# A change to a kernel

A Trainium2 kernel in raw Bass. Each change is traced through the code before it is run; then its result is given, and at the end why.

## The inputs

From the reference program:

~~~python
kernel_name = 'mk_gnn_resnorm_d4_gnn_r8_03eb74'
~~~

The reference program's inputs, by name, type and shape:

~~~text
x: float32 [1250, 1024]
src: int32 [21250]
dst: int32 [21250]
edge_type_8: int32 [21250]
L0_gnn_W: float32 [1024, 1024]
L0_gnn_b: float32 [1024]
L1_gnn_W_self0: float32 [1024, 1024]
L1_gnn_W_neigh0: float32 [1024, 1024]
L1_gnn_b0: float32 [1024]
L1_gnn_W_self1: float32 [1024, 1024]
L1_gnn_W_neigh1: float32 [1024, 1024]
L1_gnn_b1: float32 [1024]
L2_gnn_rms_w: float32 [1024]
L2_gnn_W_down: float32 [1024, 256]
L2_gnn_Wl: float32 [256, 256]
L2_gnn_Wr: float32 [256, 256]
L2_gnn_att: float32 [4, 64]
L2_gnn_W_up: float32 [256, 1024]
L3_gnn_weight: float32 [8, 1024, 1024]
L3_gnn_root: float32 [1024, 1024]
L3_gnn_bias: float32 [1024]
L3_gnn_w_gate: float32 [2048, 1024]
L3_gnn_b_gate: float32 [1024]
~~~

## The kernel

This version passes the check below. Parts that the changes do not touch are left out, as marked.

~~~python
from contextlib import ExitStack
import concourse.bass as bass
from concourse import mybir
F32 = mybir.dt.float32
F32R = mybir.dt.float32r
F16 = mybir.dt.float16
I32 = mybir.dt.int32
ALU = mybir.AluOpType
ACT = mybir.ActivationFunctionType
AX = mybir.AxisListType
N = 1250
D = 1024
NT = 10
EP = 125
ET = 170
NREL = 8
ROWS = [128] * 9 + [98]
HW = [640, 610]
HC = [[(0, 384), (384, 256)], [(0, 384), (384, 226)]]
CH = [(0, 418), (418, 416), (834, 416)]
TPAD = 1280
RPAD = 10240
LN_EPS = 1e-5
RMS_EPS = 1e-6
NEG = -3.0e38
XS = 1024.0
# ... lines 27 to 32 left out
class Queue:
# ... lines 34 to 36 left out
    def wait(self, tok):
        sem, v = tok
        if v > self.seen.get(sem, 0):
            self.seen[sem] = v
            self.items.append(lambda e: e.wait_ge(sem.h, v))
    def put(self, fn, deps, sem, k):
        last = {}
        for s, v in deps:
            last[s] = max(v, last.get(s, 0))
        for t in last.items():
            self.wait(t)
        if sem is None:
            self.items.append(fn)
            return None
        sem.n += k
        self.items.append(lambda e: fn(e).then_inc(sem.h, k))
        return (sem, sem.n)
# ... lines 54 to 56 left out
def program(nc, x, xt, src, dst, ety, w0, b0, ws0, wn0, bb0, ws1, wn1, bb1, rmsw, wdown, wl, wr, att, wup,
            wrel, root, bias, wgate, bgate, out):
    ctx = ExitStack()
    with ctx:
        def sem(name):
            return Sem(ctx.enter_context(nc.semaphore(name)))
        def at(name, shape, dt, kb):
            return nc.alloc_sbuf_tensor_at(name, shape, dt, offset=BASE + int(kb * KB))
        def dram(name, shape):
            return nc.dram_tensor(name, shape, F32, kind="Internal").ap()
        T0 = [dram(f"T0_{i}", (TPAD, N)) for i in range(3)]
        TR = dram("TR", (RPAD, N))
        EM = dram("EM", (TPAD, N * 4))
        X1 = dram("X1", (N, D))
        X2 = dram("X2", (N, D))
        HD = dram("HD", (N, D))
        ZD = dram("ZD", (N, D))
        XL = dram("XL", (N, 256))
        XR = dram("XR", (N, 256))
        PE, DV, AC, PL, SP = Queue(), Queue(), Queue(), Queue(), Queue()
        P, V, A, G = sem("P"), sem("V"), sem("A"), sem("G")
        dmas = []
        def dsem(name):
            s = sem(name)
            dmas.append(s)
            return s
        def pe(fn, *deps):
            return PE.put(fn, deps, P, 1)
        def dv(fn, *deps, chain=True):
            if chain:
                DV.wait((V, V.n))
            return DV.put(fn, deps, V, 1)
        def ac(fn, *deps):
            return AC.put(fn, deps, A, 1)
        def pl(fn, *deps):
            return PL.put(fn, deps, G, 1)
        def dma(q, s, o, i, *deps, scattered=False):
            return q.put(lambda e: e.dma_start(o, i, allow_slow_non_contiguous=scattered), deps, s, 16)
        def barrier(also=()):
            for q in (PE, DV, AC, SP):
                for s in (P, V, A, *bar_dmas, *also):
                    q.wait((s, s.n))
        banks = [ctx.enter_context(nc.psum_tensor(f"ps{i}", [128, 512], F32)) for i in range(8)]
        free = [[] for _ in range(8)]
        turn = [0]
        def bank(n=8):
            b = turn[0] % n
            turn[0] += 1
            return b, banks[b]
        def mm(b, ap, pairs, *deps):
            for t in (*free[b], *deps):
                PE.wait(t)
            n = len(pairs)
            for q, (l, r) in enumerate(pairs):
                f = (lambda e, l=l, r=r, q=q: e.matmul(ap, l, r, start=(q == 0), stop=(q == n - 1)))
                tok = PE.put(f, (), P if q == n - 1 else None, 1)
            return tok
        ident = at("ident", [128, 128], F32, 0)
        lmask = at("lmask", [128, 128], F32, 0.5)
        zero = at("zero", [128, 250], F32, 1)
        neg = at("neg", [128, 250], F32, 2)
        bc = at("bc", [128, D], F32, 3)
# ... lines 119 to 125 left out
        tt = [at(f"tt{i}", [128, 256], F32, 11.75 + i) for i in range(5)]
# ... lines 127 to 136 left out
        dinv = at("dinv", [128, 10], F32, 18.09375)
        rms = at("rms", [128, 10], F32, 18.15625)
        t10 = at("t10", [128, 10], F32, 18.21875)
        mvb = at("mvb", [128, NT, 2], F32, 18.28125)
        rsd = at("rsd", [128, NT], F32, 18.375)
        vpe = at("vpe", [128, NT], F32, 18.4375)
        nmr = at("nmr", [128, NT], F32, 18.5)
        stb = at("stb", [128, NT, 4, 6], F32, 18.5625)
        O = 19.5
        g_zero = pl(lambda e: e.memset(zero[:, :], 0.0))
        g_neg = pl(lambda e: e.memset(neg[:, :], NEG))
# ... lines 148 to 154 left out
        pl(lambda e: e.iota(trash_i[:, 1:2], pattern=[[0, 1]], base=NREL * N * N, channel_multiplier=1))
        g_const = pl(lambda e: e.memset(onesf[:, :], 1.0))
        def fill(s, table, value, r0, r1, *deps):
            n = (r1 - r0) // 128 * (table.shape[1] // 250)
            return dma(SP, s, table[r0:r1, :].rearrange("(p a) (b f) -> p (a b) f", p=128, f=250),
                       value[:, None, :].broadcast_to([128, n, 250]), *deps)
        s_e = dsem("s_e")
# ... lines 162 to 178 stand in the diff
        dv(lambda e: e.tensor_copy(onesr[:, :], onesf[:, :]), chain=False)
        dv(lambda e: e.scalar_tensor_tensor(out=key[:, 0, :], in0=ef[:, 1, :], scalar=float(N), in1=ef[:, 0, :],
                                            op0=ALU.mult, op1=ALU.add))
        dv(lambda e: e.scalar_tensor_tensor(out=key[:, 1, :], in0=ef[:, 2, :], scalar=float(N), in1=ef[:, 0, :],
                                            op0=ALU.mult, op1=ALU.add))
        t_key = dv(lambda e: e.scalar_tensor_tensor(out=key[:, 1, :], in0=key[:, 1, :], scalar=float(N),
                                                    in1=ef[:, 1, :], op0=ALU.mult, op1=ALU.add))
        t_adr = {}
        def dedupe(w, t0, n):
            for g in range(t0, t0 + n, 4):
                ts = list(range(g, min(g + 4, t0 + n)))
                b, ps = bank()
                for t in free[b]:
                    PE.wait(t)
# ... lines 193 to 195 left out
                for m, t in enumerate(ts):
                    pv = ps[0:EP, 125 * m:125 * m + 125]
                    dv(lambda e, pv=pv, t=t: e.tensor_scalar(
                        out=eqj[:, 0, :], in0=pv, scalar1=key[:, w, t:t + 1], scalar2=0.0, op0=ALU.is_equal,
                        op1=ALU.add, accum_out=cnt[:, w, t:t + 1]), tok)
                    last = dv(lambda e, pv=pv, t=t: e.scalar_tensor_tensor(
# ... lines 202 to 207 stand in the diff
                                         scalar2=-1.0, op0=ALU.subtract, op1=ALU.mult))
            dv(lambda e: e.tensor_tensor(ef[:, w, s], ef[:, w, s], dup[:, w, s], ALU.mult))
            tok = dv(lambda e: e.tensor_tensor(adr[:, w, s], ef[:, w, s], key[:, w, s], ALU.add))
# ... lines 211 to 217 stand in the diff
                out=flat, out_offset=bass.IndirectOffsetOnAxis(ap=adr[:, w, t:t + 1], axis=0),
# ... lines 219 to 231 stand in the diff
                b, ps = bank()
                tok = mm(b, ps[0:r, :], [(xin[:, k, 128 * i:128 * i + r], wt[:, k, 512 * j:512 * j + 512])
                                         for k in range(8)], t_w0)
# ... lines 235 to 264 stand in the diff
            scatter(s_tr, TR, 1, t, RPAD * N - 1, t_z1, (s_tr, s_tr.n), t_adr[1, t])
        t_tr = (s_tr, s_tr.n)
        pv = psd[:, 0:20].rearrange("p (i c) -> p i c", c=2)
        dv(lambda e: e.tensor_copy(deg[:, 0:9], pv[:, 0:9, 0]), t_d)
        free[bd] = [dv(lambda e: e.tensor_copy(deg[0:98, 9:10], pv[0:98, 9:10, 0]))]
        def rsqrt(y, v, t, deps=()):
            s = ac(lambda e: e.activation(y, v, ACT.Sqrt), (V, V.n), *deps)
            dv(lambda e: e.reciprocal(y, y), s)
            dv(lambda e: e.tensor_tensor(t, v, y, ALU.mult))
            dv(lambda e: e.tensor_tensor(t, t, y, ALU.mult))
            dv(lambda e: e.tensor_scalar(out=t, in0=t, scalar1=-0.5, scalar2=1.5, op0=ALU.mult, op1=ALU.add))
            return dv(lambda e: e.tensor_tensor(y, y, t, ALU.mult))
        def stats(i, j, v, deps):
            return dv(lambda e: e.bn_stats(stb[0:ROWS[i], i, j, :], v), *deps, chain=False)
        def aggregate(i, n):
            r = ROWS[i]
            return dv(lambda e: e.bn_aggr(mvb[0:r, i, :], stb[0:r, i, 0:n, :].rearrange("p a b -> p (a b)")))
        def rstd(i0, i1):
            dv(lambda e: e.tensor_scalar(out=vpe[:, i0:i1], in0=mvb[:, i0:i1, 1], scalar1=LN_EPS, scalar2=None, op0=ALU.add))
            rsqrt(rsd[:, i0:i1], vpe[:, i0:i1], nmr[:, i0:i1])
            return dv(lambda e: e.scalar_tensor_tensor(out=nmr[:, i0:i1], in0=mvb[:, i0:i1, 0], scalar=-1.0,
                                                       in1=rsd[:, i0:i1], op0=ALU.mult, op1=ALU.mult))
# ... lines 287 to 290 left out
        for i in range(NT):
            r = ROWS[i]
            t1 = ac(lambda e, i=i, r=r: e.mul(yhi[0:r, i, :], yraw[0:r, i, :], dis[0:r, i:i + 1]), t_dis)
            t_y.append(dv(lambda e, i=i, r=r: e.scalar_tensor_tensor(
                out=ylo[0:r, i, :], in0=yraw[0:r, i, :], scalar=dis[0:r, i:i + 1], in1=yhi[0:r, i, :].bitcast(F32),
                op0=ALU.mult, op1=ALU.subtract), t1, chain=False))
        dv(lambda e: e.tensor_scalar(out=dinv[:, 0:9], in0=dinv[:, 0:9], scalar1=1.0, scalar2=None, op0=ALU.max))
        dv(lambda e: e.tensor_scalar(out=dinv[0:98, 9:10], in0=dinv[0:98, 9:10], scalar1=1.0, scalar2=None, op0=ALU.max))
        dv(lambda e: e.reciprocal(dinv[:, 0:9], dinv[:, 0:9]))
        dv(lambda e: e.reciprocal(dinv[0:98, 9:10], dinv[0:98, 9:10]))
        xT = at("xT", [128, 8, N], F32, O)
# ... lines 302 to 308 stand in the diff
            r = ROWS[i]
            for h in range(2):
                b, ps = bank()
                for t in (*free[b], *deps):
                    PE.wait(t)
                for m in range(4):
                    k = 4 * h + m
                    f = (lambda e, k=k, m=m, ps=ps: e.transpose(
                        ps[:, 128 * m:128 * m + r], tile[0:r, 128 * k:128 * k + 128], ident[0:r, 0:r]))
                    tok = PE.put(f, (), P if m == 3 else None, 1)
                pv = ps[:, :].rearrange("p (m c) -> p m c", m=4)[:, :, 0:r]
                s = (slice(None), slice(4 * h, 4 * h + 4), slice(128 * i, 128 * i + r))
                if split:
                    t = ac(lambda e, pv=pv, s=s: e.activation(xth[s], pv, ACT.Copy), tok)
                    free[b] = [dv(lambda e, pv=pv, s=s: e.tensor_tensor(xtl[s], pv, xth[s].bitcast(F32), ALU.subtract),
                                  t, chain=False)]
# ... lines 325 to 353 stand in the diff
        for i in range(NT):
            r, a = ROWS[i], i % 4
            t_x = dma(SP, s_xr[a], zt[a][0:r, :], x[128 * i:128 * i + r, :], *used[a])
            for j in range(2):
                b, ps = bank()
                c = slice(512 * j, 512 * j + 512)
# ... lines 360 to 363 left out
                    op0=ALU.mult, op1=ALU.add), tok, t_x, chain=False)]
                stats(i, j, zt[a][0:r, c], free[b])
            aggregate(i, 2)
            t_rs = rstd(i, i + 1)
            t_n[i] = ac(lambda e, i=i, r=r, a=a: e.activation(
                zt[a][0:r, :], zt[a][0:r, :], ACT.Identity, scale=rsd[0:r, i:i + 1], bias=nmr[0:r, i:i + 1]), t_rs)
# ... lines 370 to 390 stand in the diff
        wp = [at(f"wp{i}", [128, 8, 128], F32, O + 179.5 + 4 * i) for i in range(2)]
# ... lines 392 to 399 stand in the diff
            for m in range(2):
                a = wturn[0] % 2
                wturn[0] += 1
                t0 = dma(SP, s_wp[a], wp[a][:, :, :], w[2 * q + m], *wp_used[a])
                c = slice(128 * m, 128 * m + 128)
                t1 = ac(lambda e, a=a, c=c: e.activation(wb[n][:, 0, :, c], wp[a][:, :, :], ACT.Copy), t0, *wb_used[n])
                t2 = dv(lambda e, a=a, c=c: e.tensor_tensor(wb[n][:, 1, :, c], wp[a][:, :, :],
                                                            wb[n][:, 0, :, c].bitcast(F32), ALU.subtract), t1, chain=False)
                wp_used[a] = [t2]
            return t2
        def three(i, n):
# ... lines 411 to 483 stand in the diff
        xlx = at("xlx", [128, NT, 4, 65], F32, O + 150)
        xrn = at("xrn", [128, NT, 256], F32, O + 160.25)
        atb = at("atb", [128, 256], F32, O + 171)
# ... lines 487 to 532 stand in the diff
            b, ps = bank()
# ... lines 534 to 542 stand in the diff
        def logits(z, tmp, tgt, m, xa, xb, *deps):
            pr = z.shape[0]
            dv(lambda e: e.tensor_tensor(z, xa, xb, ALU.add), *deps, chain=False)
            dv(lambda e: e.scalar_tensor_tensor(out=tmp.rearrange("p m f -> p (m f)"), in0=z.rearrange("p m f -> p (m f)"),
                                                scalar=0.2, in1=z.rearrange("p m f -> p (m f)"), op0=ALU.mult,
                                                op1=ALU.max))
# ... lines 549 to 553 left out
        s_ed = dsem("s_ed")
# ... lines 555 to 563 left out
        s_g = [dsem(f"s_g{i}") for i in range(2)]
        s_sc = dsem("s_sc")
        t_ee = {}
        used = [[], []]
# ... lines 568 to 573 left out
        for t in range(ET):
# ... lines 575 to 580 left out
            if m == NB - 1:
                last = logits(gl[a][:, :, :], gr[a][:, :, :],
# ... lines 583 to 588 left out
                put_logits(t - LAG)
        for t in range(ET - LAG, ET):
            put_logits(t)
        t_sc = (s_sc, s_sc.n)
        for k in range(NT):
            rk = ROWS[k]
# ... lines 595 to 601 stand in the diff
        NPT = 11
        pt = [at(f"pt{i}", [128, 4, 128], F32, O + 128 + 2 * i) for i in range(NPT)]
        gn = at("gn", [128, NT, 256], F32, O + 160.25)
        gT = at("gT", [128, 2, N], F32, O + 170.25)
        wu = at("wu", [128, 2, D], F32, O + 180.25)
        mx = at("mx", [128, 2, 4], F32, O + 69.5)
        rd = at("rd", [128, 2, 4], F32, O + 69.5625)
        s_eb = [dsem(f"s_eb{i}") for i in range(2)]
        t_wu = dma(SP, s_wd, wu[:, :, :], wup.rearrange("(k p) n -> p k n", p=128))
        t_exp, t_eb, eb_used, t_max = {}, {}, [[], []], {}
        pt_used = [[] for _ in range(NPT)]
        pb_used = [[] for _ in range(6)]
        pturn = [0]
        parts_of, t_sum, t_gn = {}, {}, {}
        def load_logits(i):
# ... lines 617 to 631 stand in the diff
            r, s = ROWS[i], (4 * i + h) % 6
            parts_of[i, h] = []
            for g in range(3):
                ks = list(range(4 * g, min(4 * g + 4, NT)))
                b, ps = bank(6)
                for t in (*free[b], t_exp[i, h]):
                    PE.wait(t)
# ... lines 639 to 644 left out
                for kk, rk in ([(ks, 128)] if g < 2 else [(ks[0:1], 128), (ks[1:2], 98)]):
                    m0 = kk[0] - ks[0]
                    pv = ps[0:rk, :].rearrange("p (m c) -> p m c", m=4)[:, m0:m0 + len(kk), 0:r]
                    last = dv(lambda e, n=n, kk=kk, rk=rk, m0=m0, pv=pv: e.tensor_tensor(
# ... lines 649 to 654 left out
        def weighted_sum(i, h):
            r, b = ROWS[i], 6 + i % 2
            prs = parts_of[i, h]
            tok = mm(b, banks[b][0:r, 65 * h:65 * h + 65],
                     [(pt[n][0:ROWS[k], m, 0:r], xlx[0:ROWS[k], k, h, :]) for n, k, m, _ in prs], prs[-1][3])
            for n, _, _, _ in prs:
                pt_used[n] = [tok]
            t_sum[i] = tok
        def normalise(i):
            r, a, b = ROWS[i], i % 2, 6 + i % 2
            pv = banks[b][0:r, 0:260].rearrange("p (h c) -> p h c", h=4)
# ... lines 666 to 672 left out
        def turn_back(i):
            r = ROWS[i]
            b, ps = bank(6)
            for t in (*free[b], t_gn[i]):
                PE.wait(t)
            for k in range(2):
                f = (lambda e, k=k: e.transpose(
                    ps[:, 128 * k:128 * k + r], gn[0:r, i, 128 * k:128 * k + 128], ident[0:r, 0:r]))
                tok = PE.put(f, (), P if k == 1 else None, 1)
            free[b] = [ac(lambda e: e.activation(
# ... lines 683 to 689 stand in the diff
        for g, (i, h) in enumerate(heads):
            turn_over(i, h)
            if g + 2 < len(heads):
                i2, h2 = heads[g + 2]
# ... lines 694 to 707 stand in the diff
        t_gT = (A, A.n)
        z3 = [at(f"z3{i}", [128, D], F32, O + 4 * i) for i in range(NT)]
        s_2l = dsem("s_2l")
        t_2l = [dma(SP, s_2l, z3[i][0:ROWS[i], :], X2[128 * i:128 * i + ROWS[i], :], *eb_used[0],
                    *(eb_used[1] if i > 3 else ())) for i in range(NT)][-1]
        bar_dmas = [*s_eb, s_wd]
        barrier()
# ... lines 715 to 726 left out
        s_ar = [dsem(f"s_ar{i}") for i in range(4)]
        s_wq = [dsem(f"s_wq{i}") for i in range(3)]
        s_br = dsem("s_br")
# ... lines 730 to 735 left out
        def load_counts(n, k):
            (h, rel), q, rk = halves[n], (NT * n + k) % 4, ROWS[k]
            w = HW[h]
            t0 = dma(SP, s_ar[q], ar[q][0:rk, 0:w], TR[rel * N + 128 * k:rel * N + 128 * k + rk, 640 * h:640 * h + w],
# ... lines 740 to 765 left out
        for i in range(NT):
            r = ROWS[i]
            for j in range(2):
# ... lines 769 to 771 left out
                free[b] = [dv(lambda e, r=r, i=i, c=c, ps=ps: e.tensor_tensor(z3[i][0:r, c], ps[0:r, :], z3[i][0:r, c], ALU.add),
                              tok, t_2l, chain=False)]
# ... lines 774 to 776 left out
            if i in (4, 9):
                t_rs = rstd(i - 4, i + 1)
                for q in range(i - 4, i + 1):
                    r = ROWS[q]
                    t1 = ac(lambda e, r=r, q=q: e.activation(z3[q][0:r, :], z3[q][0:r, :], ACT.Identity,
# ... lines 782 to 859 left out
        on = [at(f"on{i}", [128, D], F32, O + 80 + 4 * i) for i in range(5)]
        s_out = dsem("s_out")
# ... lines 862 to 871 left out
        for h in range(2):
            tiles = [[5 * h, 5 * h + 1, 5 * h + 2], [5 * h + 3, 5 * h + 4]]
            for f in range(8):
                for c, (o0, cn) in enumerate(HC[h]):
                    b, ps = bank()
                    for t in free[b]:
                        PE.wait(t)
# ... lines 879 to 889 left out
            def gate(o, c, c0, o0, cn, b, ps, tok):
# ... lines 891 to 893 left out
                for t in free[bx]:
                    PE.wait(t)
# ... lines 896 to 899 left out
                t2 = dv(lambda e: e.scalar_tensor_tensor(
# ... lines 901 to 916 left out
            for m, i in enumerate(range(5 * h, 5 * h + 5)):
                r = ROWS[i]
                for j in range(2):
                    b, ps = bank()
                    for t in (*free[b], t_r):
                        PE.wait(t)
# ... lines 923 to 943 left out
        for s in dmas:
            SP.wait((s, s.n))
# ... lines 946 to 963 left out
        dv(lambda e, i=i: e.tensor_tensor(zg[0:r, i, :].rearrange("p (h d) -> p h d", h=4), xlx[0:r, i, :, 0:64],
                                          xrn[0:r, i, :].rearrange("p (h d) -> p h d", h=4), ALU.add), dep)
        dv(lambda e, i=i: e.scalar_tensor_tensor(out=zh[0:r, i, :], in0=zg[0:r, i, :], scalar=0.2, in1=zg[0:r, i, :],
                                                 op0=ALU.mult, op1=ALU.max))
        dv(lambda e, i=i: e.tensor_tensor(zg[0:r, i, :], zh[0:r, i, :], atb[0:r, :], ALU.mult))
# ... lines 969 to 975 left out
def kernel(**inputs):
# ... lines 977 to 981 left out
    for name in _INS:
# ... lines 983 to 990 left out
        args.append(nc.dram_tensor(f"in_{name}", a.shape, mybir.dt.from_np(a.dtype), kind="ExternalInput").ap())
    args.append(nc.dram_tensor("out_0", (N, D), F32, kind="ExternalOutput").ap())
# ... lines 993 to 995 left out
~~~

## The check

Each version is built for the chip and then run in the instruction-level simulator with its race detector on. The run must end, and the outputs must be finite and agree with the reference within bounds. A version can fail by a data race, a semaphore race, a deadlock, NaN or inf, wrong values, a read of memory that it has not written, or a refusal by the build. The simulator fills memory that was never written with NaN and refuses most reads of bytes that still belong to an earlier tile. The race detector takes semaphore waits and drains, with what follows from them, as order. Queue order serves between TensorE's matmuls and transposes, except in the row-tile case below; on another engine it does not order a compute instruction's write after an earlier compute instruction's read, whatever the distance. It also counts as data races, when nothing orders them, two engines on one PSUM bank and 32-partition quadrant, reads included; two matmuls from different row tiles of one tiling mode into one bank and quadrant; and two Pool instructions in which different Q7 cores both read or both write the same 16 partitions, the cores being counted from each operand's start partition. A wait on an engine's compute instruction covers its earlier compute instructions. Most reads of SBUF or PSUM bytes last written under another tensor's name are refused, padding included.

## Change 1, to the kernel above

~~~diff
--- before.py
+++ after.py
@@ -162,17 +162,19 @@
         for n, a in enumerate((src, dst, ety)):
             t_e = dma(SP, s_e, ei[:, n, :], a.rearrange("(p t) -> p t", t=ET))
         s_z0 = [dsem(f"s_z0{i}") for i in range(3)]
-        t_z0 = [fill(s_z0[i], T0[i], zero, 0, TPAD, g_zero) for i in range(3)]
+        t_z0 = []
+        for i in range(3):
+            t_z0.append(fill(s_z0[i], T0[i], zero, 0, TPAD, *(t_z0[-1:] or [g_zero])))
         s_w0 = dsem("s_w0")
-        xin = at("xin", [128, 8, N], F32, O + 80)
-        wt = at("wt", [128, 8, D], F32, O + 137)
-        dma(SP, s_w0, xin[:, :, :], xt)
+        wt = at("wt", [128, 8, D], F32, O + 40)
+        xin = at("xin", [128, 8, N], F32, O + 72)
+        dma(SP, s_w0, xin[:, :, :], xt, t_z0[2])
         t_w0 = dma(SP, s_w0, wt[:, :, :], w0)
         s_bc = dsem("s_bc")
         t_b = dma(SP, s_bc, bc[:, :], b0.rearrange("(a n) -> a n", a=1).broadcast_to([128, D]))
         s_z1 = dsem("s_z1")
-        for c in range(3):
-            fill(s_z1, TR, zero, 1280 * c, 1280 * c + 1280)
+        for c in range(4):
+            fill(s_z1, TR, zero, 1280 * c, 1280 * c + 1280, t_w0)
         t_ef = dv(lambda e: e.tensor_copy(ef[:, :, :], ei[:, :, :]), t_e)
         dv(lambda e: e.tensor_copy(trash[:, :], trash_i[:, :]), g_const, chain=False)
         dv(lambda e: e.tensor_copy(ident16[:, :], ident[:, :]), chain=False)
@@ -202,6 +204,7 @@
                         out=eqj[:, 1, :], in0=pv, scalar=key[:, w, t:t + 1], in1=lmask[0:EP, 0:125],
                         op0=ALU.is_equal, op1=ALU.mult, accum_out=dup[:, w, t:t + 1]))
                 free[b] = [last]
+                yield
             s = slice(t0, t0 + n)
             dv(lambda e: e.tensor_scalar(out=dup[:, w, s], in0=dup[:, w, s], scalar1=1.0, scalar2=None, op0=ALU.min))
             dv(lambda e: e.tensor_scalar(out=ef[:, w, s], in0=key[:, w, s], scalar1=trash[0:EP, w:w + 1],
@@ -211,7 +214,8 @@
             for t in range(t0, t0 + n):
                 t_adr[w, t] = tok
         for q in range(10):
-            dedupe(0, 17 * q, 17)
+            for _ in dedupe(0, 17 * q, 17):
+                pass
         def scatter(s, table, w, t, bound, *deps):
             flat = table.rearrange("a b -> (a b)").rearrange("(c d) -> c d", d=1)
             return PL.put(lambda e: e.indirect_dma_start(
@@ -219,13 +223,15 @@
                 in_=cnt[:, w, t:t + 1], in_offset=None, bounds_check=bound, oob_is_err=True, compute_op=ALU.add),
                 deps, s, 16)
         s_t0 = [dsem(f"s_t0{i}") for i in range(3)]
-        for t in range(ET):
-            s = s_t0[t % 3]
-            scatter(s, T0[t % 3], 0, t, TPAD * N - 1, t_z0[t % 3], (s, s.n), t_adr[0, t])
+        order = ([0] * 9 + [0, 1] * 9 + [1, 2, 0] * ET)[:ET]
+        for t, n in enumerate(order):
+            s = s_t0[n]
+            scatter(s, T0[n], 0, t, TPAD * N - 1, t_z0[n], (s, s.n), t_adr[0, t])
         t_t0 = [(s, s.n) for s in s_t0]
         bar_dmas = []
         yraw = at("yraw", [128, NT, D], F32, O)
         t_ones = dv(lambda e: e.memset(mvb[:, :, :], 1.0), chain=False)
+        more = (None for q in range(5) for _ in dedupe(1, 34 * q, 34))
         for i in range(NT):
             r = ROWS[i]
             for j in range(2):
@@ -235,30 +241,34 @@
                 free[b] = [dv(lambda e, i=i, j=j, r=r, ps=ps: e.tensor_tensor(
                     yraw[0:r, i, 512 * j:512 * j + 512], ps[0:r, :], bc[0:r, 512 * j:512 * j + 512], ALU.add),
                     tok, t_b, chain=False)]
-        for q in range(5):
-            dedupe(1, 34 * q, 34)
+                for _ in range(2):
+                    next(more, None)
+        for _ in more:
+            pass
         bp = at("bp", [128, NT, N], F32R, O + 137)
-        slab = [[at(f"slab{a}{i}", [128, N], F32, O + 40 + 5 * (3 * a + i)) for i in range(3)] for a in range(2)]
-        s_sl = [[dsem(f"s_sl{a}{i}") for i in range(3)] for a in range(2)]
-        used = [[], []]
+        slab = [at(f"slab{i}", [128, N], F32, O + 111.5 + 5 * i) for i in range(5)]
+        s_sl = [dsem(f"s_sl{i}") for i in range(5)]
+        used = [[] for _ in range(5)]
         bd, psd = bank()
         t_ones = dv(lambda e: e.memset(deg[:, :], 1.0))
         for k in range(NT):
-            r, a = ROWS[k], k % 2
-            toks = [dma(SP, s_sl[a][n], slab[a][n][0:r, :], T0[n][128 * k:128 * k + r, :], t_t0[n], *used[a])
-                    for n in range(3)]
-            t0 = dv(lambda e, a=a, r=r: e.tensor_tensor(slab[a][0][0:r, :], slab[a][0][0:r, :], slab[a][1][0:r, :], ALU.add),
-                    *toks, chain=False)
-            t1 = dv(lambda e, a=a, r=r, k=k: e.scalar_tensor_tensor(
-                out=bp[0:r, k, :], in0=slab[a][0][0:r, :], scalar=1.0, in1=slab[a][2][0:r, :], op0=ALU.mult, op1=ALU.add,
-                accum_out=dinv[0:r, k:k + 1]), t0, t_ones, chain=False)
-            used[a] = [t1]
+            r = ROWS[k]
+            sl = [(3 * k + n) % 5 for n in range(3)]
+            toks = [dma(SP, s_sl[a], slab[a][0:r, :], T0[n][128 * k:128 * k + r, :], t_t0[n], *used[a])
+                    for n, a in enumerate(sl)]
+            t0 = dv(lambda e, sl=sl, r=r: e.tensor_tensor(slab[sl[0]][0:r, :], slab[sl[0]][0:r, :], slab[sl[1]][0:r, :],
+                                                          ALU.add), *toks[0:2], chain=False)
+            t1 = dv(lambda e, sl=sl, r=r, k=k: e.scalar_tensor_tensor(
+                out=bp[0:r, k, :], in0=slab[sl[0]][0:r, :], scalar=1.0, in1=slab[sl[2]][0:r, :], op0=ALU.mult,
+                op1=ALU.add, accum_out=dinv[0:r, k:k + 1]), t0, toks[2], t_ones, chain=False)
+            used[sl[1]] = [t0]
+            used[sl[0]] = used[sl[2]] = [t1]
             t_bp = dv(lambda e, r=r, k=k: e.tensor_tensor(
                 bp[0:r, k, 128 * k:128 * k + r], bp[0:r, k, 128 * k:128 * k + r].bitcast(F32), ident[0:r, 0:r], ALU.add))
         for i in range(NT):
             t_d = mm(bd, psd[0:ROWS[i], 2 * i:2 * i + 2],
                      [(bp[0:ROWS[k], k, 128 * i:128 * i + ROWS[i]], onesr[0:ROWS[k], :]) for k in range(NT)], t_bp)
-        for c in range(3, 8):
+        for c in range(4, 8):
             t_z1 = fill(s_z1, TR, zero, 1280 * c, 1280 * c + 1280)
         s_tr = dsem("s_tr")
         for t in range(ET):
@@ -302,7 +312,7 @@
         xtl = at("xtl", [128, 8, N], F32R, O)
         xth = at("xth", [128, 8, N], F32R, O + 39.25)
         am = at("am", [128, NT, N], F32R, O + 78.5)
-        zt = [at(f"zt{i}", [128, D], F32, O + 121 + 4 * i) for i in range(4)]
+        zt = [at(f"zt{i}", [128, D], F32, kb) for i, kb in enumerate((3, 11.75, O + 128, O + 132))]
         s_xr = [dsem(f"s_xr{i}") for i in range(4)]
         s_xo = [dsem(f"s_xo{i}") for i in range(4)]
         def transpose_rows(i, tile, deps, split):
@@ -325,29 +335,31 @@
                 else:
                     free[b] = [ac(lambda e, pv=pv, s=s: e.activation(xT[s], pv, ACT.Copy), tok)]
             return tok
-        def turn_counts(k):
-            rk = ROWS[k]
+        def turn_counts(d):
+            r = ROWS[d]
             for g in range(3):
                 b, ps = bank()
-                ds = list(range(4 * g, min(4 * g + 4, NT)))
+                ks = list(range(4 * g, min(4 * g + 4, NT)))
                 for t in free[b]:
                     PE.wait(t)
-                for m, d in enumerate(ds):
-                    f = (lambda e, m=m, d=d, ps=ps: e.transpose(
-                        ps[0:rk, 128 * m:128 * m + ROWS[d]],
-                        bp[0:ROWS[d], d, 128 * k:128 * k + rk].bitcast(F32), ident[0:ROWS[d], 0:ROWS[d]]))
-                    tok = PE.put(f, (), P if d == ds[-1] else None, 1)
-                w = sum(ROWS[d] for d in ds)
-                o = am[0:rk, k, 512 * g:512 * g + w]
-                later = [t for u in used for t in u] if k >= 8 else []
-                if g == k // 4:
-                    t = dv(lambda e, ps=ps, o=o, w=w: e.tensor_copy(o, ps[0:rk, 0:w]), tok, *later, chain=False)
-                    free[b] = [t]
-                    blk = am[0:rk, k, 128 * k:128 * k + rk]
-                    dv(lambda e: e.tensor_tensor(blk, blk.bitcast(F32), ident[0:rk, 0:rk], ALU.subtract), t, chain=False)
-                else:
-                    free[b] = [ac(lambda e, ps=ps, o=o, w=w: e.activation(o, ps[0:rk, 0:w], ACT.Copy), tok, *later)]
-        used = [[] for _ in range(4)]
+                for m, k in enumerate(ks):
+                    f = (lambda e, m=m, k=k, ps=ps: e.transpose(
+                        ps[0:ROWS[k], 128 * m:128 * m + r], bp[0:r, d, 128 * k:128 * k + ROWS[k]].bitcast(F32),
+                        ident[0:r, 0:r]))
+                    tok = PE.put(f, (), P if k == ks[-1] else None, 1)
+                for k0, n, rk in ((4 * g, 4, 128),) if g < 2 else ((8, 1, 128), (9, 1, 98)):
+                    pv = ps[0:rk, :].rearrange("p (m c) -> p m c", m=4)[:, k0 - 4 * g:k0 - 4 * g + n, 0:r]
+                    o = am[0:rk, k0:k0 + n, 128 * d:128 * d + r]
+                    if g == 1:
+                        t = dv(lambda e, pv=pv, o=o: e.tensor_copy(o, pv), tok, chain=False)
+                    else:
+                        t = ac(lambda e, pv=pv, o=o: e.activation(o, pv, ACT.Copy), tok)
+                    if k0 <= d < k0 + n:
+                        blk = am[0:r, d, 128 * d:128 * d + r]
+                        dv(lambda e: e.tensor_tensor(blk, blk.bitcast(F32), ident[0:r, 0:r], ALU.subtract), t, chain=False)
+                free[b] = [t]
+            return tok
+        used = [[t_bp] for _ in range(4)]
         t_n = {}
         def turn_x1(i):
             used[i % 4].append(transpose_rows(i, zt[i % 4], [t_n[i]], i >= 8))
@@ -370,21 +382,11 @@
             used[a] = [dma(AC, s_xo[a], X1[128 * i:128 * i + r, :], zt[a][0:r, :], t_n[i])]
             if i > 0:
                 turn_x1(i - 1)
-        for k in range(8):
-            turn_counts(k)
-            t1 = ac(lambda e, k=k: e.activation(xth[:, k, 0:1024], xT[:, k, 0:1024], ACT.Copy), (P, P.n))
-            dv(lambda e, k=k: e.tensor_tensor(xtl[:, k, 0:1024], xT[:, k, 0:1024], xth[:, k, 0:1024].bitcast(F32),
-                                              ALU.subtract), t1, chain=False)
-            if k == 4:
-                turn_x1(9)
-        turn_counts(8)
-        turn_counts(9)
-        t_xt = (V, V.n)
-        s_em = dsem("s_em")
-        for c in range(2):
-            t_em = fill(s_em, EM, neg, 640 * c, 640 * c + 640, g_neg)
-        bar_dmas = [*s_xr, *s_xo]
-        barrier()
+        t_bp_read = {}
+        turn_x1(9)
+        for d in (8, 9, 2, 3, 4, 5, 6, 7, 0, 1):
+            t_bp_read[d] = turn_counts(d)
+        t_x1 = (P, P.n)
         hhi = at("hhi", [128, NT, 256], F32R, O + 127.5)
         hlo = at("hlo", [128, NT, 256], F32R, O + 137.5)
         wb = [at(f"wb{i}", [128, 2, 8, 256], F32R, O + 147.5 + 16 * i) for i in range(2)]
@@ -392,8 +394,8 @@
         s_wp = [dsem(f"s_wp{i}") for i in range(2)]
         s_ho = [dsem(f"s_ho{i}") for i in range(5)]
         s_tx = [dsem(f"s_tx{i}") for i in range(5)]
-        wp_used = [[], []]
-        wb_used = [[], []]
+        wp_used = [[t_bp_read[9]], [t_bp_read[9]]]
+        wb_used = [[t_bp_read[5]], [t_bp_read[7]]]
         tt_used = [[] for _ in range(5)]
         wturn, tturn = [0], [0]
         def load_w(w, q, n):
@@ -411,73 +413,128 @@
             s = slice(128 * i, 128 * i + ROWS[i])
             return [p for k in range(8) for p in ((xth[:, k, s], wb[n][:, 0, k, :]), (xth[:, k, s], wb[n][:, 1, k, :]),
                                                   (xtl[:, k, s], wb[n][:, 0, k, :]))]
-        def sage(ws, wn, bias_v, dest, inner, first):
-            t_b = dma(SP, s_bc, bc[:, :], bias_v.rearrange("(a n) -> a n", a=1).broadcast_to([128, D]))
-            t_n, t_s = first
+        def sage(ws, wn, t_n, ready, finish):
+            t_xi = {0: ready(0)}
             for q in range(4):
-                cq = slice(256 * q, 256 * q + 256)
                 for i in range(NT):
                     r = ROWS[i]
+                    if q == 0 and i + 1 < NT:
+                        t_xi[i + 1] = ready(i + 1)
                     b, ps = bank()
-                    tok = mm(b, ps[0:r, 0:256], three(i, 0), t_n)
+                    tok = mm(b, ps[0:r, 0:256], three(i, 0), *t_n, *t_xi[i])
                     t1 = ac(lambda e, i=i, r=r, ps=ps: e.activation(hhi[0:r, i, :], ps[0:r, 0:256], ACT.Copy), tok)
                     t_h = dv(lambda e, i=i, r=r, ps=ps: e.tensor_tensor(
                         hlo[0:r, i, :], ps[0:r, 0:256], hhi[0:r, i, :].bitcast(F32), ALU.subtract), t1, chain=False)
                     free[b] = [t_h]
+                    if q == 0 and i == 8:
+                        t_s = [load_w(ws, 0, 1)]
                 wb_used[0] = [tok]
                 for i in range(NT):
-                    r, a = ROWS[i], tturn[0] % 5
-                    tturn[0] += 1
+                    r = ROWS[i]
                     b, ps = bank()
-                    mm(b, ps[0:r, 0:256], three(i, 1), t_s)
+                    mm(b, ps[0:r, 0:256], three(i, 1), *t_s)
                     tok = mm(b, ps[0:r, 256:512], [(am[0:ROWS[k], k, 128 * i:128 * i + r], h[0:ROWS[k], k, :])
-                                                   for k in range(NT) for h in (hhi, hlo)], t_h)
-                    if inner:
-                        t0 = dv(lambda e, r=r, a=a, cq=cq, ps=ps: e.tensor_tensor(
-                            tt[a][0:r, :], ps[0:r, 0:256], bc[0:r, cq], ALU.add), tok, t_b, *tt_used[a], chain=False)
-                    else:
-                        t_x = dma(SP, s_tx[a], tt[a][0:r, :], X1[128 * i:128 * i + r, cq], *tt_used[a])
-                        t0 = dv(lambda e, r=r, a=a, cq=cq, ps=ps: e.tensor_tensor(
-                            tt[a][0:r, :], tt[a][0:r, :], bc[0:r, cq], ALU.add), t_x, t_b, chain=False)
-                        t0 = dv(lambda e, r=r, a=a, ps=ps: e.tensor_tensor(
-                            tt[a][0:r, :], tt[a][0:r, :], ps[0:r, 0:256], ALU.add), tok, t0, chain=False)
-                    last = dv(lambda e, i=i, r=r, a=a, ps=ps: e.scalar_tensor_tensor(
-                        out=tt[a][0:r, :], in0=ps[0:r, 256:512], scalar=dinv[0:r, i:i + 1], in1=tt[a][0:r, :],
-                        op0=ALU.mult, op1=ALU.add), t0, chain=False)
-                    free[b] = [last]
-                    if inner:
-                        last = ac(lambda e, r=r, a=a: e.activation(tt[a][0:r, :], tt[a][0:r, :], ACT.Relu), last)
-                    else:
-                        stats(i, q, tt[a][0:r, :], (last,))
-                    tt_used[a] = [dma(AC, s_ho[a], dest[128 * i:128 * i + r, cq], tt[a][0:r, :], last), (V, V.n)]
+                                                   for k in range(NT) for h in (hhi, hlo)], t_h, (A, t_am_a), (V, t_am_v))
+                    wb_used[1] = [tok]
+                    free[b] = [finish(q, i, r, ps, tok)]
                     if i == 3 and q < 3:
-                        t_n = load_w(wn, q + 1, 0)
-                wb_used[1] = [tok]
+                        t_n = [load_w(wn, q + 1, 0)]
                 if q < 3:
-                    t_s = load_w(ws, q + 1, 1)
-        bar_dmas = [*s_wp, *s_ho, s_bc]
-        sage(ws0, wn0, bb0, HD, True, (load_w(wn0, 0, 0), load_w(ws0, 0, 1)))
-        barrier()
-        lt = [at(f"lt{i}", [128, D], F32, O + 127.5 + 4 * i) for i in range(5)]
-        s_lt = [dsem(f"s_lt{i}") for i in range(5)]
-        used = [[] for _ in range(5)]
-        first = (load_w(wn1, 0, 0), load_w(ws1, 0, 1))
-        for i in range(NT):
-            r, a = ROWS[i], i % 5
-            t_l = dma(SP, s_lt[a], lt[a][0:r, :], HD[128 * i:128 * i + r, :], *used[a])
-            used[a] = [transpose_rows(i, lt[a], [t_l], True)]
-        bar_dmas = [*s_lt]
-        barrier()
-        bar_dmas = [*s_wp, *s_ho, *s_tx, s_bc]
-        sage(ws1, wn1, bb1, ZD, False, first)
-        for i in range(NT):
-            aggregate(i, 4)
-        t_rs = rstd(0, NT)
-        dv(lambda e: e.tensor_tensor(t10[:, :], rsd[:, :], rsd[:, :], ALU.mult))
-        dv(lambda e: e.tensor_tensor(t10[:, :], t10[:, :], mvb[:, :, 1], ALU.mult))
-        dv(lambda e: e.tensor_scalar(out=vpe[:, :], in0=t10[:, :], scalar1=RMS_EPS, scalar2=None, op0=ALU.add))
-        t_rms = rsqrt(rms[:, :], vpe[:, :], t10[:, :])
-        barrier()
+                    t_s = [load_w(ws, q + 1, 1)]
+        def load_bias(v, *deps):
+            return dma(SP, s_bc, bc[:, :], v.rearrange("(a n) -> a n", a=1).broadcast_to([128, D]), *deps)
+        t_am_a, t_am_v = A.n, V.n
+        first = [load_w(wn0, 0, 0)]
+        stores = [(s, s.n) for s in s_xo]
+        for q in (DV, AC, SP):
+            for t in stores:
+                q.wait(t)
+        t_b = load_bias(bb0, t_x1)
+        s_em = dsem("s_em")
+        for c in range(2):
+            t_em = fill(s_em, EM, neg, 640 * c, 640 * c + 640, g_neg)
+        def split_x1(i):
+            if i >= 8:
+                return [(A, t_am_a), (V, t_am_v)]
+            s = (slice(None), slice(None), slice(128 * i, 128 * i + 128))
+            t = ac(lambda e: e.activation(xth[s], xT[s], ACT.Copy))
+            return [dv(lambda e: e.tensor_tensor(xtl[s], xT[s], xth[s].bitcast(F32), ALU.subtract), t, chain=False)]
+        t_hd = {}
+        def finish_inner(q, i, r, ps, tok):
+            a = tturn[0] % 5
+            tturn[0] += 1
+            cq = slice(256 * q, 256 * q + 256)
+            t = dv(lambda e: e.tensor_tensor(tt[a][0:r, :], ps[0:r, 0:256], bc[0:r, cq], ALU.add),
+                   tok, t_b, *tt_used[a], chain=False)
+            last = dv(lambda e: e.scalar_tensor_tensor(
+                out=tt[a][0:r, :], in0=ps[0:r, 256:512], scalar=dinv[0:r, i:i + 1], in1=tt[a][0:r, :],
+                op0=ALU.mult, op1=ALU.add), t, chain=False)
+            t = ac(lambda e: e.activation(tt[a][0:r, :], tt[a][0:r, :], ACT.Relu), last)
+            t_st = dma(AC, s_ho[a], HD[128 * i:128 * i + r, cq], tt[a][0:r, :], t)
+            t_hd.setdefault(i, []).append(t_st)
+            tt_used[a] = [t_st]
+            return last
+        sage(ws0, wn0, first, split_x1, finish_inner)
+        NL = 4
+        lt = [at(f"lt{i}", [128, D], F32, O + 163.5 + 4 * i) for i in range(NL)]
+        s_lt = [dsem(f"s_lt{i}") for i in range(NL)]
+        lt_used = [[(P, P.n)] for _ in range(NL)]
+        t_lt = {}
+        def load_h(i):
+            r, a = ROWS[i], i % NL
+            t_lt[i] = dma(SP, s_lt[a], lt[a][0:r, :], HD[128 * i:128 * i + r, :], *lt_used[a], *t_hd[i])
+        first = [load_w(wn1, 0, 0)]
+        t_b = load_bias(bb1, (V, V.n))
+        for i in range(NL):
+            load_h(i)
+        def turn_h(i):
+            lt_used[i % NL] = wb_used[1] = [transpose_rows(i, lt[i % NL], [t_lt[i]], True)]
+            if i + NL < NT:
+                load_h(i + NL)
+            return [(A, A.n), (V, V.n)]
+        zl = [at(f"zl{i}", [128, D], F32, kb) for i, kb in enumerate(
+            (11.75, O + 147.5, O + 151.5, O + 155.5, O + 159.5, O + 179.5, O + 183.5))]
+        NZ = len(zl)
+        s_zl = [dsem(f"s_zl{i}") for i in range(NZ)]
+        s_x2 = [dsem(f"s_x2{i}") for i in range(NZ)]
+        t_zl, t_x2, z_rows = {}, {}, {}
+        t3 = [at("t31", [128, 256], F32, 1), at("t32", [128, 256], F32, 2), tt[4]]
+        def finish_outer(q, i, r, ps, tok):
+            cq = slice(256 * q, 256 * q + 256)
+            if q == 3 and i == 0:
+                slots = [*tt_used[0], *tt_used[1], *tt_used[2], *tt_used[3]], *[wb_used[0]] * 4, *[wp_used[0] + wp_used[1]] * 2
+                for m in range(NZ):
+                    rm = ROWS[m]
+                    dma(SP, s_zl[m], zl[m][0:rm, 0:768], ZD[128 * m:128 * m + rm, 0:768], *slots[m], *z_rows[m])
+                    t_zl[m] = dma(SP, s_zl[m], zl[m][0:rm, 768:1024], X1[128 * m:128 * m + rm, 768:1024])
+            kept = q == 3 and i < NZ
+            if kept:
+                o, t_x = zl[i][0:r, 768:1024], t_zl[i]
+            else:
+                a = tturn[0] % 5 if q < 3 else i - NZ + 2
+                tturn[0] += 1
+                o = (tt[a] if q < 3 else t3[i - NZ])[0:r, :]
+                t_x = dma(SP, s_tx[a], o, X1[128 * i:128 * i + r, cq], *tt_used[a], *((t_em,) if q == 3 else ()))
+            t = dv(lambda e: e.tensor_tensor(o, o, bc[0:r, cq], ALU.add), t_x, t_b, chain=False)
+            t = dv(lambda e: e.tensor_tensor(o, o, ps[0:r, 0:256], ALU.add), tok, t, chain=False)
+            last = dv(lambda e: e.scalar_tensor_tensor(out=o, in0=ps[0:r, 256:512], scalar=dinv[0:r, i:i + 1], in1=o,
+                                                       op0=ALU.mult, op1=ALU.add), t, chain=False)
+            t = stats(i, q, o, (last,))
+            if not kept:
+                z_rows.setdefault(i, []).append(dma(AC, s_ho[a], ZD[128 * i:128 * i + r, cq], o, last))
+                tt_used[a] = [z_rows[i][-1], t]
+            if q == 3:
+                aggregate(i, 4)
+                t_rs[i] = rstd(i, i + 1)
+                if kept:
+                    norm_x2(i, ())
+            return last
+        def norm_x2(i, t):
+            r, a = ROWS[i], i % NZ
+            t_x2[i] = ac(lambda e: e.activation(zl[a][0:r, :], zl[a][0:r, :], ACT.Identity, scale=rsd[0:r, i:i + 1],
+                                                bias=nmr[0:r, i:i + 1]), t_rs[i], *t)
+            t_st[i] = dma(AC, s_x2[a], X2[128 * i:128 * i + r, :], zl[a][0:r, :], t_x2[i])
+        t_rs, t_st = {}, {}
         wd = at("wd", [128, 8, 256], F32, O + 127.5)
         wlr = at("wlr", [128, 2, 2, 256], F32, O + 135.5)
         xd = at("xd", [128, 2, N], F32, O + 140)
@@ -487,46 +544,40 @@
         zg = at("zg", [128, NT, 256], F32, O)
         zh = at("zh", [128, NT, 256], F32, O + 10)
         ed = at("ed", [128, NT, 4], F32, O + 20)
-        zl = [at(f"zl{i}", [128, D], F32, O + 40 + 4 * i) for i in range(5)]
-        xn = [at(f"xn{i}", [128, D], F32, O + 60 + 4 * i) for i in range(4)]
-        s_zl = [dsem(f"s_zl{i}") for i in range(5)]
-        s_x2 = [dsem(f"s_x2{i}") for i in range(5)]
         s_wd = dsem("s_wd")
-        used = [[] for _ in range(5)]
-        xn_used = [[] for _ in range(4)]
-        def load_z(i):
-            r, a = ROWS[i], i % 5
-            return dma(SP, s_zl[a], zl[a][0:r, :], ZD[128 * i:128 * i + r, :], *used[a])
-        t_z = [load_z(i) for i in range(5)]
+        sage(ws1, wn1, first, turn_h, finish_outer)
+        t_l1 = (P, P.n)
         dma(SP, s_wd, rw[:, :], rmsw.rearrange("(k p) -> p k", p=128), scattered=True)
-        dma(SP, s_wd, wd[:, :, :], wdown.rearrange("(k p) n -> p k n", p=128))
+        dma(SP, s_wd, wd[:, :, :], wdown.rearrange("(k p) n -> p k n", p=128), t_l1)
         dma(SP, s_wd, wlr[:, 0, :, :], wl.rearrange("(k p) n -> p k n", p=128))
         dma(SP, s_wd, wlr[:, 1, :, :], wr.rearrange("(k p) n -> p k n", p=128))
         t_wd = dma(SP, s_wd, atb[:, :],
-                   att.rearrange("h d -> (h d)").rearrange("(a n) -> a n", a=1).broadcast_to([128, 256]))
-        for i in range(NT):
-            r, a, m = ROWS[i], i % 5, i % 4
-            t_n = dv(lambda e, i=i, a=a, r=r: e.tensor_scalar(
-                out=zl[a][0:r, :], in0=zl[a][0:r, :], scalar1=mvb[0:r, i, 0:1], scalar2=rsd[0:r, i:i + 1],
-                op0=ALU.subtract, op1=ALU.mult), t_z[i], t_rms, chain=False)
-            t_s = ac(lambda e, i=i, a=a, m=m, r=r: e.mul(xn[m][0:r, :], zl[a][0:r, :], rms[0:r, i:i + 1]),
-                     t_n, t_rms, *xn_used[m])
-            used[a] = [dma(AC, s_x2[a], X2[128 * i:128 * i + r, :], zl[a][0:r, :], t_n), t_s]
-            xn_used[m] = [transpose_rows(i, xn[m], [t_s], False)]
-            if i + 5 < NT:
-                t_z.append(load_z(i + 5))
-        t_xt = (A, A.n)
+                   att.rearrange("h d -> (h d)").rearrange("(a n) -> a n", a=1).broadcast_to([128, 256]), t_l1)
+        dv(lambda e: e.tensor_tensor(t10[:, :], rsd[:, :], rsd[:, :], ALU.mult))
+        dv(lambda e: e.tensor_tensor(t10[:, :], t10[:, :], mvb[:, :, 1], ALU.mult))
+        dv(lambda e: e.tensor_scalar(out=vpe[:, :], in0=t10[:, :], scalar1=RMS_EPS, scalar2=None, op0=ALU.add))
+        t_rms = rsqrt(rms[:, :], vpe[:, :], t10[:, :])
         t_wd2 = dv(lambda e: e.tensor_tensor(wd[:, :, :], wd[:, :, :], rw[:, :, None].broadcast_to([128, 8, 256]), ALU.mult),
                    t_wd)
-        for o in range(2):
-            for c0, cn in CH:
-                b, ps = bank()
-                tok = mm(b, ps[:, 0:cn], [(wd[:, k, 128 * o:128 * o + 128], xT[:, k, c0:c0 + cn]) for k in range(8)],
-                         t_wd2, t_xt)
-                free[b] = [ac(lambda e, o=o, c0=c0, cn=cn, ps=ps: e.activation(
-                    xd[:, o, c0:c0 + cn], ps[:, 0:cn], ACT.Copy), tok)]
+        for i in range(NT):
+            t_p = transpose_rows(i, zl[i % NZ], [t_x2[i]], False)
+            n = i + NZ
+            if n < NT:
+                r, a = ROWS[n], n % NZ
+                t = dma(SP, s_zl[a], zl[a][0:r, :], ZD[128 * n:128 * n + r, :], t_p, t_st[i], *z_rows[n])
+                norm_x2(n, (t,))
+            if i in (3, 6, 9):
+                c0, cn = CH[i // 3 - 1]
+                t_xt = (A, A.n)
+                for o in range(2):
+                    b, ps = bank()
+                    tok = mm(b, ps[:, 0:cn], [(wd[:, k, 128 * o:128 * o + 128], xT[:, k, c0:c0 + cn]) for k in range(8)],
+                             t_wd2, t_xt)
+                    free[b] = [ac(lambda e, o=o, c0=c0, cn=cn, ps=ps: e.activation(
+                        xd[:, o, c0:c0 + cn], ps[:, 0:cn], ACT.Copy), tok)]
         t_xd = (A, A.n)
-        t_on = dv(lambda e: e.memset(xlx[:, :, :, 64:65], 1.0))
+        t_kept = [t_st[i] for i in range(NT)]
+        t_on = dv(lambda e: e.memset(xlx[:, :, :, 64:65], 1.0), t_p, *t_kept)
         s_xl = dsem("s_xl")
         for i in range(NT):
             r = ROWS[i]
@@ -534,9 +585,12 @@
             for w in range(2):
                 tok = mm(b, ps[0:r, 256 * w:256 * w + 256],
                          [(xd[:, k, 128 * i:128 * i + r], wlr[:, w, k, :]) for k in range(2)], t_xd, t_wd)
-            dv(lambda e, i=i, r=r, ps=ps: e.tensor_copy(
-                xlx[0:r, i, :, 0:64], ps[0:r, 0:256].rearrange("p (h d) -> p h d", h=4)), tok, chain=False)
-            t0 = dv(lambda e, i=i, r=r, ps=ps: e.tensor_copy(xrn[0:r, i, :], ps[0:r, 256:512]), chain=False)
+            dv(lambda e, i=i, r=r, ps=ps: e.tensor_scalar(
+                out=xlx[0:r, i, :, 0:64], in0=ps[0:r, 0:256].rearrange("p (h d) -> p h d", h=4), scalar1=rms[0:r, i:i + 1],
+                scalar2=None, op0=ALU.mult), tok, chain=False)
+            t0 = dv(lambda e, i=i, r=r, ps=ps: e.tensor_scalar(
+                out=xrn[0:r, i, :], in0=ps[0:r, 256:512], scalar1=rms[0:r, i:i + 1], scalar2=None, op0=ALU.mult),
+                chain=False)
             free[b] = [t0]
             dma(AC, s_xl, XL[128 * i:128 * i + r, :].rearrange("p (h d) -> p h d", h=4), xlx[0:r, i, :, 0:64], t0)
             t_xl = dma(AC, s_xl, XR[128 * i:128 * i + r, :], xrn[0:r, i, :], t0)
@@ -595,7 +649,7 @@
             blk = (lambda k=k, rk=rk: am[0:rk, k, 128 * k:128 * k + rk])
             t_am = dv(lambda e, blk=blk, rk=rk: e.tensor_tensor(blk(), blk().bitcast(F32), ident[0:rk, 0:rk],
                                                                 ALU.add), chain=False)
-        bar_dmas = [s_wd, s_xl, s_ed, *s_g, *s_zl, *s_x2]
+        bar_dmas = [s_wd, s_xl, s_ed, *s_g]
         barrier()
         eb = [at(f"eb{i}", [128, N, 4], F32, O + 19.75 * i) for i in range(2)]
         pb = [at(f"pb{i}", [128, N], F32, O + 40 + 4.90625 * i) for i in range(6)]
@@ -617,15 +671,15 @@
             r, a = ROWS[i], i % 2
             t_eb[i] = dma(SP, s_eb[a], eb[a][0:r, :, :], EM[128 * i:128 * i + r, :].rearrange("p (s h) -> p s h", h=4),
                           t_sc, *eb_used[a])
-        def maxima(i):
+        def maxima(i, h):
             r, a = ROWS[i], i % 2
-            t_max[i] = dv(lambda e: e.tensor_reduce(
-                out=mx[0:r, a, :], in_=eb[a][0:r, :, :].rearrange("p s h -> p h s"), axis=AX.X, op=ALU.max, negate=True),
+            t_max[i, h] = dv(lambda e: e.tensor_reduce(
+                out=mx[0:r, a, h:h + 1], in_=eb[a][0:r, :, h], axis=AX.X, op=ALU.max, negate=True),
                 t_eb[i], *eb_used[a], chain=False)
         def exponentials(i, h):
             r, a, n = ROWS[i], i % 2, (4 * i + h) % 6
             t_exp[i, h] = ac(lambda e: e.activation(pb[n][0:r, :], eb[a][0:r, :, h], ACT.Exp, bias=mx[0:r, a, h:h + 1]),
-                             t_max[i], *pb_used[n])
+                             t_max[i, h], *pb_used[n])
             if h == 3:
                 eb_used[a] = [t_exp[i, h]]
         def turn_over(i, h):
@@ -683,7 +737,8 @@
                 gT[:, :, 128 * i:128 * i + r], ps[:, 0:256].rearrange("p (k c) -> p k c", k=2)[:, :, 0:r], ACT.Copy), tok)]
         load_logits(0)
         load_logits(1)
-        maxima(0)
+        for h in range(4):
+            maxima(0, h)
         exponentials(0, 0)
         exponentials(0, 1)
         heads = [(i, h) for i in range(NT) for h in range(4)]
@@ -694,14 +749,15 @@
                 exponentials(i2, h2)
                 if h2 == 3 and i2 + 2 < NT:
                     load_logits(i2 + 2)
-            if h == 0 and i + 1 < NT:
-                maxima(i + 1)
-            if g > 0:
-                weighted_sum(*heads[g - 1])
-            if h == 1 and i > 0:
+            if i + 1 < NT:
+                maxima(i + 1, h)
+            if g > 1:
+                weighted_sum(*heads[g - 2])
+            if h == 2 and i > 0:
                 normalise(i - 1)
             if h == 3 and i > 0:
                 turn_back(i - 1)
+        weighted_sum(NT - 1, 2)
         weighted_sum(NT - 1, 3)
         normalise(NT - 1)
         turn_back(NT - 1)
~~~

### Trace

**Step 1. The hunks in order.**
- T0 fills are chained; `wt` moves to O+40 and `xin` to O+72; TR fills are split 4 and 4.
- `dedupe` becomes a generator; the scatter order changes; relation dedupes are interleaved with the yraw matmuls.
- Slabs become five at O+111.5, with five semaphores.
- `zt` moves to kb 3, 11.75, O+128 and O+132.
- `turn_counts` walks d; its stores into `am` use other slices.
- The barriers around both sage layers go, and tokens replace them. `lt` becomes four tiles at O+163.5.
- New `zl` has seven tiles at 11.75, O+147.5, 151.5, 155.5, 159.5, 179.5 and 183.5. New `t31` and `t32` are at kb 1 and 2.
- RMS scaling moves behind the wl/wr matmuls. The down projection is interleaved with the transposes.
- Maxima are taken per head; weighted sums lag two heads.

**Step 2. Early layout.** `wt` is 32 KiB, so O+40..72. `xin` is 40000 B, so O+72..111.06. The slabs end at O+136.4, and `bp` runs O+137..185.83. There is no overlap. For slabs, k=0 takes 0,1,2 and k=1 takes 3,4,0. The reload of slab 0 waits `used[0]=[t1]`, and `t1` waited all three loads. k=9 takes 2,3,4 under the same waits.

**Step 3. zt over old bytes.** zt[0] lies on `bc` and zt[2], zt[3] on the last slabs. `used = [[t_bp] for _ in range(4)]` is a V token after DVE's `bc` and slab reads, so these close.

**Step 4. bp against wb, wp, hlo.** bp[d] starts at O+137+4.883d. wb0 (147.5..163.5) meets d=2..5 and waits `t_bp_read[5]`. wb1 (163.5..179.5) meets d=5..8 and waits `t_bp_read[7]`; 8 was turned first. wp meets 8 and 9 and waits `t_bp_read[9]`. hhi and hlo are written after PE tokens later than d=1. The X1 stores out of zt are waited in `for t in stores`. All hold.

**Step 5. split_x1.** Does ACT read `xT` written by ACT with no wait? ACT already waited on PE tokens of `turn_counts`. Those thirty bank turns each waited `free[b]`, which includes the ACT stores of xT. `xtl` overwrites the same elements after `t`. Tiles 8 and 9 were written split, and `three` waits t_am_a and t_am_v.

**Step 6. Layer 2 input.** `lt` lies on wb1. The loads wait (P, P.n) after sage 1 and the four `t_hd[i]` tokens. `wb_used[1]` is the transpose token, and `load_w(ws,0,1)` at i=8 comes after turn_h(9), so it waits the last transposes.

**Step 7. t31 over zero.** `t3` begins with `at("t31", [128, 256], F32, 1)`, and `zero` is also at kb 1. At q=3, i=7, SP's DMA writes t31 with waits tt_used[2] and t_em. Are the TR fills, which read `zero`, awaited? Only `scatter(s_tr, TR, ..., t_z1, ...)` on Pool waits s_z1, and the first printed users of that chain come later. t_em is a different DMA's semaphore. The Trainium skill's DMA page says completion is not FIFO per issuing engine, though it also says a completion write follows earlier writes of its SDMA engine, and both fills have 128 partitions. This stays a likely unordered pair, not a certain one, and some lines are left out.

**Step 8. First zl use.** At q=3, i=0 the slots are tt_used 0..3, wb_used[0] four times, and wp_used. All seven tiles have waits. Rows 0..767 come from ZD after three `z_rows` tokens, the last 256 from X1. `norm_x2` waits t_rs, a later V token. Seven tiles are kept; 7, 8 and 9 go through t31, t32 and tt[4].

**Step 9. zl reloads against xd.** After sage, i=0 transposes zl[0] and loads tile 7 there. At i=1, n=8 gives a=1, so tile 8 is loaded into zl[1], normalised in place by ACT, and stored to X2 on the ACT queue as t_st[8]. zl[1] occupies O+147.5..151.5. `xd = at("xd", [128, 2, N], F32, O + 140)` occupies 10000 B, O+140..149.77. Row o=1 starts at O+144.883.

At i=3, CH[0]=(0,418) ends at O+146.52, below zl[1]. At i=6, CH[1]=(418,416) ends at column 834, O+148.14. Columns from 670 on lie in zl[1], over its first 164 elements. zl[1] still holds tile 8, which PE transposes at i=8.

**Step 10. Is the overlap ordered?** The write is `xd[:, o, c0:c0+cn]` by ACT, waiting only PE's `tok`. The X2 store of tile 8 reads the same bytes. Its token t_st[8] appears only in the `t_kept` memset, after the loop; the reload waits t_st[0], t_st[1] and t_st[2]. ACT issued that store earlier, but issue order does not finish the read. So ACT writes bytes a DMA may still be reading, and nothing orders the two.

Two iterations later the transpose of tile 8 waits `t_x2[8]`, which predates the xd write, and reads bytes now named xd. That read could give wrong values, but it comes after the race.

**Step 11. Down projection otherwise.** i=3 covers tiles 0..3 (512 ≥ 418), i=6 needs 834 ≤ 896, and i=9 takes all. `wd` waits t_l1. `rw`'s address is left out. Scaling by `rms[0:r, i:i+1]` after wl/wr is the same row factor, with a PSUM input and an SBUF output, which is legal.

**Step 12. Attention.** turn_over(g) reuses pt slots last used no later than head g-3, summed at g-1. normalise(i-1) at h=2 follows the sum of (i-1,3) at h=1. maxima(i+1,0) at h=0 precedes exponentials(i+1,0) at h=2. The mx reuse waits exp(i-1,3). All close.

**Step 13. Weighing.** The xd write over zl[1] follows from printed addresses on every schedule. Its first form is an unordered ACT write against the X2 store's read at i=6; the stale-name read at i=8 comes second. The `zero`/t31 pair, if flagged, is earlier and of the same kind. A data race is the forecast, with wrong values as the alternative.

Verdict before the run: it fails with a data race (chance of passing: 6 in 100).

### Result

The version failed with a data race.

~~~text
RaceCondition: Single-core race (core 0)
WRITE(xd_124) without proper synchronization with prior op READ(zl1_114) that updates s_x21 to 32, but this WRITE only waited on s_x21 >= 16. The prior op is SDMA packets on HWDGE queue of Activation (qActDynamicHW) engines 0,1,2,3,4,5,6,7,8,9,10,11,12,13,14,15 (#91 on engine 0).
Prior Instruction I-31540 : ACT DMACopy wait:S[A]>=285 out=[dt.float32@X2_set+1048576:[[1024, 128], [1, 1024]]] in=[dt.float32@zl1_114_set:[[1024, 128], [1, 1024]]] queue=qActDynamicHW mode=Copy oob_is_err=True cce_op=AluOpType.bypass single_packet=False ant_dge_precooked=True  update:S[s_x21]+=16
Current Instruction I-31572 : ACT Activation wait:S[P]>=718 out=[dt.float32@xd_124_set+1668:[[2500, 128], [1, 416]]] in=[dt.float32@ps7_set:[[512, 128], [1, 416]], 0, 1, 0] func=ActivationFunctionType.Copy  update:S[A]++1
~~~

## Trying a fix

Steps 9 and 10 found this fault: I-31572 is ACT's write of `xd` row 0 at offset 1668 (column 417 on, in fact from 418 less one counted element apart), and I-31540 is tile 8's X2 store from `zl1`. `xd` needs bytes outside every `zl` tile.

~~~diff
--- before.py
+++ after.py
@@ -538,5 +538,5 @@
         wd = at("wd", [128, 8, 256], F32, O + 127.5)
         wlr = at("wlr", [128, 2, 2, 256], F32, O + 135.5)
-        xd = at("xd", [128, 2, N], F32, O + 140)
+        xd = at("xd", [128, 2, N], F32, O + 40)
         xlx = at("xlx", [128, NT, 4, 65], F32, O + 150)
         xrn = at("xrn", [128, NT, 256], F32, O + 160.25)
~~~

At O+40 to O+49.77 `xd` lies inside dead `xth`, above `xT`, which ends at O+39.06, and clear of all `zl` tiles. ACT's writes wait PE tokens later than the last `xth` reads. The risk is a left-out gather tile there; it likely waits the XL and XR stores, which follow PE's reads of `xd`. The fault should close, and the later phases look ordered. Chance of passing: 82 in 100.

The patched version passed the check.

The run confirms the move: with `xd` at `O + 40` the race is gone, and no other fault showed. The patched version was not run on a chip. The patch cures the fault, adds no wait and gives up no overlap. The "row 0" and "column 417 on" in the text before the patch are false: 1668 = 1250 + 418, so the write starts at column 418 of row 1. The gather-tile risk was a guess at left-out lines.

## Why change 1 failed

An engine's write must be ordered behind an earlier read of the same bytes by a DMA on the ACT queue, as here, by a wait on that DMA's completion or by what follows from other waits. The message shows that it was not: the write of `xd` had waited for `s_x21` at 16 only, and the store of tile 8 takes it to 32. The Trainium skill's DMA page makes the completion semaphore the available ordering. Before the change, placement protected these lines: `zl` and `xn` lay in `O + 40` to `O + 76`, clear of `xd`.

The results could be wrong on hardware too (not run). The store may send `xd` values to X2, and nothing protects tile 8's first 164 columns until PE transposes them at i=8.

The trace in hindsight. The forecast was right, and steps 9 and 10 decided it: the pair that they found is the one refused.

Step 7 is false in "Only `scatter(s_tr, TR, ..., t_z1, ...)` on Pool waits s_z1": the final `for s in dmas` loop on SP waits it too, though after t31's use. Its "likely unordered pair" is false too: the TR fills and the load of t31 are both SP DMAs over 128 partitions, so one partition's packets share a ring, where a later packet's write comes after an earlier packet's read. The patched version keeps the printed fill and t31 lines and was not refused. Step 8 is false in "Rows 0..767 come from ZD": `zl[m][0:rm, 0:768]` takes columns 0 to 767 of the tile's rows from ZD, and columns 768 to 1023 come from X1. Step 10's later read at i=8 was not reached; the patched version has no such overlap. Step 10 is also too sure that this read meets bytes of `xd`: PE's transposes of tile 8 wait `t_x2[8]` and the `free[b]` of banks last used at i=5, so nothing orders them after the `xd` write of i=6.

To carry over. When a change gives a tile a new address or keeps it alive longer, compare its byte range with each buffer written while it is in use. Where they overlap, look for what orders each such write behind every read of the tile, a DMA's read included.
